# A change to a kernel

A Trainium2 kernel in raw Bass. Each change is traced through the code before it is run; then its result is given, and at the end why.

## The inputs

The reference program's inputs, by name, type and shape:

~~~text
L0_attn_x: float32 [2, 2048, 256]
L0_attn_f_in_w: float32 [1160, 256]
L0_attn_f_conv_w: float32 [640, 4]
L0_attn_f_conv_b: float32 [640]
L0_attn_f_dt_bias: float32 [8]
L0_attn_f_A_log: float32 [8]
L0_attn_f_Dp: float32 [8]
L0_attn_f_norm_w: float32 [512]
L0_attn_f_out_w: float32 [256, 512]
L0_attn_b_in_w: float32 [1160, 256]
L0_attn_b_conv_w: float32 [640, 4]
L0_attn_b_conv_b: float32 [640]
L0_attn_b_dt_bias: float32 [8]
L0_attn_b_A_log: float32 [8]
L0_attn_b_Dp: float32 [8]
L0_attn_b_norm_w: float32 [512]
L0_attn_b_out_w: float32 [256, 512]
L0_ffn_q_w: float32 [256, 256]
L0_ffn_k_w: float32 [256, 256]
L0_ffn_v_w: float32 [256, 256]
L0_ffn_out_w: float32 [256, 256]
L0_ffn_gate_w: float32 [256, 256]
L0_ffn_gate_b: float32 [256]
L0_ffn_scale_w: float32 [16, 16]
L0_ffn_n1_g: float32 [256]
L0_ffn_n1_b: float32 [256]
L0_ffn_n2_g: float32 [256]
L0_ffn_n2_b: float32 [256]
L0_ffn_moe_gate_w: float32 [256, 8]
L0_ffn_moe_gate_b: float32 [8]
L0_ffn_w1: float32 [8, 256, 512]
L0_ffn_b1: float32 [8, 512]
L0_ffn_ln_g: float32 [8, 512]
L0_ffn_ln_b: float32 [8, 512]
L0_ffn_w2: float32 [8, 512, 256]
L0_ffn_b2: float32 [8, 256]
L0_ffn_res_scale: float32 [8]
~~~

## The kernel

This version passes the check below. Parts that the changes do not touch are left out, as marked.

~~~python
from contextlib import ExitStack
import concourse.bass as bass
from concourse import mybir
from concourse.alu_op_type import AluOpType as ALU
F32 = mybir.dt.float32
BF16 = mybir.dt.bfloat16
U32 = mybir.dt.uint32
ACT = mybir.ActivationFunctionType
AX_X = mybir.AxisListType.X
P = 128
BATCH, SEQ, D = 2, 2048, 256
TOK = BATCH * SEQ
NCH = TOK // P
KD = D // P
BLK = 512
CPB = BLK // P
NBLK = TOK // BLK
BPS = SEQ // BLK
DI, NST, NH, HP = 512, 64, 8, 64
CI = DI // P
CX = (DI + 2 * NST) // P
TAPS = 4
EPS = 1e-5
AH, HD = 16, 16
NE, FF = 8, 512
FT = FF // P
class Signal:
    def __init__(self, sem, events, by):
        self.sem, self.events, self.by, self.raised = sem, list(events), by, 0
        self.value = {e: by * (i + 1) for i, e in enumerate(self.events)}
    def up(self, *event):
        e = event[0] if len(event) == 1 else event
        assert self.events[self.raised] == e, (self.events[self.raised], e)
        self.raised += 1
        return self.sem, self.by
    def at(self, *event):
        return self.sem, self.value[event[0] if len(event) == 1 else event]
# ... lines 38 to 42 left out
    def up(self):
        self.n += 1
        return self.sem, 1
    def last(self, back=0):
        return self.sem, self.n - back
# ... lines 48 to 53 left out
    def events(self, name, events):
        return Signal(self.engine(name), events, 1)
    def own(self, name):
        return Own(self.engine(name))
    def dma(self, name, events):
        return Signal(self.nc.alloc_semaphore(name), events, 16)
# ... lines 60 to 63 left out
def heads(ap, n, w):
    return ap.rearrange("p (h q) -> p h q", h=n, q=w)
def over_last(ap, w):
    return ap.unsqueeze(2).to_broadcast([ap.shape[0], ap.shape[1], w])
def over_mid(ap, n):
    return ap.unsqueeze(1).to_broadcast([ap.shape[0], n, ap.shape[1]])
def lagged(stages, n):
    for b in range(n + max(lag for _, lag in stages)):
        for what, lag in stages:
            if 0 <= b - lag < n:
                yield what, b - lag
def var_on_vector(nc, ve, own, src, stat, mv, rstd, n, ready):
# ... lines 76 to 83 left out
            nc.vector.bn_aggr(mv[:, i, :], stat[:, i, :]).then_inc(*own.up())
    ve.wait_ge(*own.last())
# ... lines 86 to 92 stand in the diff
        return ctx.enter_context(nc.psum_tensor(name, shape, dt))
    x = sb("x_in", [P, NCH, D])
# ... lines 95 to 101 left out
    neg_a = sb("neg_a", [P, 2 * NH])
    raw = sb("dt_raw", [P, 2, NCH * NH])
    tmp = sb("dt_tmp", [P, 2, NCH * NH])
    lg = sb("dt_log", [P, 2, NCH * NH])
# ... lines 106 to 136 stand in the diff
        def _(sp_):
            for b in range(NBLK):
                c = slice(b * CPB, (b + 1) * CPB)
                nc.sync.dma_start(x[:, c, :], xv[:, c, :]).then_inc(*x_load[b].up(0))
# ... lines 141 to 155 stand in the diff
            for b, k in turns:
                act.wait_ge(*turned.at(b, k))
                nc.scalar.copy(xnT[:, k, b * BLK:(b + 1) * BLK], tbank[(b * KD + k) % 3][:, :]).then_inc(*x_t.up(b, k))
            act.wait_ge(*dve_steps.at("softplus_in"))
            nc.scalar.activation(tmp[:, :, :], tmp[:, :, :], ACT.Exp).then_inc(*act_steps.up("exp"))
            act.wait_ge(*dve_steps.at("plus_one"))
            nc.scalar.activation(lg[:, :, :], tmp[:, :, :], ACT.Ln).then_inc(*act_steps.up("log"))
            act.wait_ge(*dt_load.all())
# ... lines 164 to 170 stand in the diff
            for what, b in order:
                if what == "turn":
# ... lines 173 to 190 left out
            m.then_inc(*pe_steps.up("dt"))
            pe.wait_ge(*dve_steps.at("tmp"))
            nc.tensor.matmul(flip[:, :], K["flip"], tmp[:, 1, :], start=True, stop=True).then_inc(*pe_steps.up("flip"))
# ... lines 194 to 207 stand in the diff
            nc.vector.tensor_copy(K["identb"], K["ident"])
            nc.vector.memset(K["power"], -0.5)
            nc.vector.memset(K["zeros"], 0.0).then_inc(*loaded["zeros"].up(0))
# ... lines 211 to 225 left out
            bias = [dt_bias[:, d * NH:(d + 1) * NH].unsqueeze(1).to_broadcast([P, NCH, NH]) for d in range(2)]
# ... lines 227 to 230 left out
            nc.vector.tensor_tensor(g3(tmp, 1), dtp[:, :, 1, :], bias[1], ALU.add).then_inc(*dve_steps.up("tmp"))
# ... lines 232 to 239 left out
            nc.vector.tensor_scalar_add(tmp[:, :, :], tmp[:, :, :], 1.0).then_inc(*dve_steps.up("plus_one"))
# ... lines 241 to 245 left out
            for d in range(2):
                v = nc.vector.tensor_tensor(g3(da, d), g3(sp["dt"], d),
                                            neg_a[:, d * NH:(d + 1) * NH].unsqueeze(1).to_broadcast([P, NCH, NH]),
# ... lines 249 to 279 stand in the diff
TILES_AT = [4, 0, 5], [1, 2, 6], [3, 7], [8]
def mamba_order():
    yield from (("project", 0, c) for tiles in TILES_AT for c in tiles)
# ... lines 283 to 286 left out
        last, more, follows = j == CPB - 1, n + 1 < NB, q + 1 < NQ
# ... lines 288 to 309 left out
def starts(q):
    return q % CPB == 0 and BLOCKS[q // CPB][2] == 0
# ... lines 312 to 314 left out
def chunk_at(q):
    n, j = divmod(q, CPB)
    return block_at(n) * CPB + (j if BLOCKS[n][0] == 0 else CPB - 1 - j)
def span(a, width, backward):
# ... lines 319 to 325 stand in the diff
        return ctx.enter_context(nc.psum_tensor(name, shape, dt))
    w_out = [sb(f"w_out{d}", [P, CI, D]) for d in range(2)]
    pre = sb("conv_in", [P, CX, TAPS - 1 + BLK])
# ... lines 329 to 357 stand in the diff
    chunks = lambda what: [q for _, q in of(what)]
    tiles = of("project")
    users = []
    for what, n, x in order:
        if what == "project":
# ... lines 363 to 378 stand in the diff
    s_summed = sems.events("state_summed", chunks("across"))
    mean_summed = sems.events("mean_summed", chunks("project_out"))
    rows_out = sems.events("rows_projected", chunks("project_out"))
    conv_in = sems.events("conv_in_stored", [(n, c) for n, c in tiles if c < CX])
    z_act = sems.events("z_stored_scalar", [(n, c) for n, c in tiles if CX <= c < CX + CI - 1])
    c_spread = sems.events("c_decay_ready", [q for q in chunks("decays_to") if not starts(q)])
    m_exp = sems.events("decay_ready", chunks("decays"))
    bc_ready = sems.events("bc_ready", [n for n, _ in of("silu_x")])
    x_ready = sems.events("x_ready", [n for n, _ in of("silu_x")])
# ... lines 388 to 395 left out
    m_ready = sems.events("m_ready", chunks("products"))
    b_ready = sems.events("b_tok_ready", chunks("products"))
    s_ready = sems.events("state_ready", chunks("across"))
    y_read = sems.events("y_read", chunks("across"))
# ... lines 400 to 405 stand in the diff
    squared = sems.events("squares_ready", chunks("across"))
    rooted = sems.events("rrms_ready", chunks("project_out"))
    own = sems.own("mamba_vector")
# ... lines 409 to 415 left out
    with nc.Block() as block:
        @block.sync
        def _(sp_):
            for d in range(2):
                nc.sync.dma_start(w_out[d][:, :, :], io[f"w_out{d}"]).then_inc(*w_out_load[d].up(0))
            sp_.wait_ge(*loaded["zeros"].at(0))
# ... lines 422 to 429 stand in the diff
                d, sl, ch = BLOCKS[n][0], n % 2, slice(x % CPB * P, (x % CPB + 1) * P)
                q, two = x, x % 2
                if what == "project":
# ... lines 433 to 439 left out
                    col = DI + c * P if c < CX else (c - CX) * P
                    for k in range(KD):
                        m = nc.tensor.matmul(bank[user][:, :], w_in[:, k, col:col + P],
# ... lines 443 to 476 stand in the diff
                        t = nc.tensor.transpose(xt[:, c * P:(c + 1) * P], xs[:, sl, c, ch], K["ident"])
# ... lines 478 to 502 stand in the diff
                    nc.tensor.matmul(bank["mean", q][:, 0:1], sq[:, two, 0, :], K["over_di"], start=True,
                                     stop=True).then_inc(*mean_summed.up(q))
                    if q % (NQ // 2) == 0:
# ... lines 506 to 508 left out
                        m = nc.tensor.matmul(bank["rows", q][:, 0:D], yg[:, two, c, :], w_out[d][:, c, :],
                                             start=(c == 0), stop=(c == CI - 1))
                    m.then_inc(*rows_out.up(q))
        @block.scalar
        def _(act):
            for what, n, x in order:
                d, sl, q, two = BLOCKS[n][0], n % 2, x, x % 2
# ... lines 516 to 522 stand in the diff
                        act.wait_ge(*gated.at((n - 1) * CPB - 1))
                    nc.scalar.copy(zs[:, sl, x - CX, :], bank["tile", n, x][:, :]).then_inc(*z_act.up(n, x))
                if what == "silu_x":
                    act.wait_ge(*conv.at(n, CI))
                    if n >= 2:
                        act.wait_ge(*products_g.at((n - 1) * CPB - 1))
# ... lines 529 to 535 stand in the diff
                    act.wait_ge(*z_act.at(n, CX + CI - 2))
# ... lines 537 to 551 stand in the diff
                    nc.scalar.mul(acc[:, chunk_at(q), :], bank["rows", q][:, 0:D],
                                  rrms[:, two:two + 1]).then_inc(*acc_act.up(q))
        @block.vector
        def _(ve):
# ... lines 556 to 563 left out
            for what, n, x in order:
                d, sl, ch = BLOCKS[n][0], n % 2, slice(x % CPB * P, (x % CPB + 1) * P)
                q, two = x, x % 2
                if what == "project" and x < CX:
# ... lines 568 to 581 stand in the diff
                    if n + 1 < NB:
                        ve.wait_ge(*conv.at(n, c))
                        if BLOCKS[n + 1][2]:
                            h = nc.vector.tensor_copy(pre[:, c, 0:TAPS - 1], pre[:, c, BLK:])
                        else:
                            h = nc.vector.memset(pre[:, c, 0:TAPS - 1], 0.0)
                        h.then_inc(*halo.up(n + 1, c))
                if what == "project" and x == CX + CI - 1:
                    ve.wait_ge(*projected.at(n, x))
                    nc.vector.tensor_copy(zs[:, sl, x - CX, :], bank["tile", n, x][:, :]).then_inc(*z_dve.up(n, x))
                if what == "products":
                    ve.wait_ge(*products_x.at(q))
                    if q >= 2:
                        ve.wait_ge(*x_w.at(q - 2))
# ... lines 596 to 619 stand in the diff
                        ve.wait_ge(*rows_out.at(q - 2))
                        ve.wait_ge(*squared.at(q - 2))
                    ve.wait_ge(*y_read.at(q))
# ... lines 623 to 634 left out
                        nc.vector.scalar_tensor_tensor(acc[:, g, :], bank["rows", q][:, 0:D], rrms[:, two:two + 1],
                                                       acc[:, g, :], ALU.mult, ALU.add).then_inc(*acc_dve.up(q))
        @block.gpsimd
        def _(po):
            for what, n, x in order:
                d, sl, ch = BLOCKS[n][0], n % 2, slice(x % CPB * P, (x % CPB + 1) * P)
                q, two = x, x % 2
                if what == "products":
                    po.wait_ge(*x_dt.at(q))
                    if q >= 2:
                        po.wait_ge(*s_summed.at(q - 2))
                    nc.gpsimd.tensor_tensor(heads(xw[:, two, :], NH, HP), heads(xdt[:, two, :], NH, HP),
# ... lines 647 to 661 stand in the diff
                        po.wait_ge(*mean_summed.at(q - 2))
                    nc.gpsimd.tensor_tensor(sq[:, two, :, :], yg[:, two, :, :], yg[:, two, :, :],
                                            ALU.mult).then_inc(*pool_own.up())
# ... lines 665 to 679 left out
ROWS = TERMS * HD
PIECES = 8
MROWS = 3
HG = 4
# ... lines 684 to 687 left out
GROUPS = [(b, g) for b in range(BATCH) for g in range(NG)]
# ... lines 689 to 692 left out
class Stacks:
    def __init__(self, nc, sems, scope, srcT):
        def sb(name, shape, dt=F32):
            return scope.enter_context(nc.sbuf_tensor(name, shape, dt))[:]
# ... lines 697 to 703 left out
        self.parts = sb("qk_parts", [P, 2, 3, BLK], BF16)
        self.ones = sb("ones_row", [MROWS, P], BF16)
        self.qk_dram = nc.dram_tensor("qk_rows", (2, P, 3, SEQ), BF16, kind="Internal").ap()
        blocks = [(n, s) for n in range(len(GROUPS)) for s in range(SB)]
        halves = [(n, j) for n in range(len(GROUPS)) for j in range(2)]
        self.loaded = sems.dma("w_qk_load", range(2))
        self.one = sems.events("ones_row_ready", [0])
        self.ones_in = sems.dma("ones_fill", [0])
        self.projected = sems.events("qk_projected", blocks)
# ... lines 713 to 720 left out
        self.rest = sems.events("qk_rest", blocks)
# ... lines 722 to 747 left out
        for s, x, _, q in S.blocks(j):
# ... lines 749 to 765 left out
        for s, x, p, _ in S.blocks(j):
# ... lines 767 to 770 left out
        for s, x, p, _ in S.blocks(j):
# ... lines 772 to 782 left out
    (_, x0, _, q0), (_, x1, _, q1) = S.blocks(j)
# ... lines 784 to 793 left out
        for s, x, p, _ in S.blocks(j):
# ... lines 795 to 797 left out
        for s, x, p, _ in S.blocks(j):
# ... lines 799 to 802 left out
    for s, _, p, q in S.blocks(j):
# ... lines 804 to 807 left out
        for kind, row, of in (("q", 0, q), ("k", w, k)):
# ... lines 809 to 817 left out
    for kind, dst, base, part in (("q", S.qs, 0, Q_TERMS[t]), ("k", S.ks, HG * HD, K_TERMS[t])):
        rows = S.qk_dram[slot, base:base + HG * HD, part, :].rearrange("(h r) c -> r h c", h=HG)
        nc.sync.dma_start(dst[t * HD:(t + 1) * HD, slot, :, :], rows).then_inc(*S.stacked[slot].up(n, t, kind))
def residual_and_values(nc, sems, ctx, K, io, mixed, srcT, S, V, src_mv, src_rstd, x1_dram, x1_saved):
    def sb(name, shape, dt=F32):
        return ctx.enter_context(nc.sbuf_tensor(name, shape, dt))
    def ps(name, shape, dt=F32):
        return ctx.enter_context(nc.psum_tensor(name, shape, dt))
# ... lines 826 to 832 left out
    tbank = [ps(f"src_t{i}", [P, BLK]) for i in range(3)]
# ... lines 834 to 836 left out
    flat = S.ks[ROWS:, :, :, :].rearrange("p a h c -> p (a h c)")
# ... lines 838 to 842 left out
        for lag, what in enumerate(("load", "mixed", "residual", "source", "turn", "values")):
# ... lines 844 to 850 left out
    users = [(what, n, j, i) for what, n, j, i in order if what in ("project", "scale")]
    bank = {u: sbank[i % 2] for i, u in enumerate(users)}
    before = {u: users[i - 2] for i, u in enumerate(users) if i >= 2}
    def bank_read(u):
        what, n, j, i = u
# ... lines 856 to 866 left out
    turned = sems.events("src_turned", turns)
# ... lines 868 to 870 left out
    own = sems.own("stage3_vector")
# ... lines 872 to 1025 left out
        for half in range(2):
# ... lines 1027 to 1037 left out
    def sb(name, shape, dt=F32):
        return ctx.enter_context(nc.sbuf_tensor(name, shape, dt))
    def ps(name, shape, dt=F32):
        return ctx.enter_context(nc.psum_tensor(name, shape, dt))
    qs, ks = S.qs, S.ks
    pt = sb("p_exp", [P, 4, 2, BLK])
# ... lines 1044 to 1054 left out
    users = [step for step in order if step[0] in ("max", "turn_rows", "turn_out", *splits)]
    bank = {u: rbank[i % 3] for i, u in enumerate(users)}
    before = {u: users[i - 3] for i, u in enumerate(users) if i >= 3}
# ... lines 1058 to 1077 left out
        what, n, j, i = step
# ... lines 1079 to 1156 left out
                        t = nc.tensor.transpose(bank[step][:, c * P:(c + 1) * P], pvs[:, c * P:(c + 1) * P], K["ident"])
# ... lines 1158 to 1243 left out
    def sb(name, shape, dt=F32):
        return ctx.enter_context(nc.sbuf_tensor(name, shape, dt))
    def ps(name, shape, dt=F32):
        return ctx.enter_context(nc.psum_tensor(name, shape, dt))
# ... lines 1248 to 1250 left out
    gb = sb("gate_b", [P, KD])
# ... lines 1252 to 1262 left out
    logit = sb("logits", [P, NCH, NE])
# ... lines 1264 to 1273 left out
    tbank = [ps(f"o_t{i}", [P, BLK]) for i in range(2)]
# ... lines 1275 to 1280 left out
    halves = [(b, i) for b in range(NBLK) for i in range(2)]
# ... lines 1282 to 1285 left out
    turned = sems.events("heads_turned", halves)
# ... lines 1287 to 1303 left out
    own = sems.own("stage5_vector")
# ... lines 1305 to 1402 left out
            nc.tensor.matmul(ranks[:, 0, :, :].rearrange("p g e -> p (g e)"), K["before"], hf, start=True, stop=True,
                             skip_group_check=True)
            nc.tensor.matmul(ranks[:, 1, :, :].rearrange("p g e -> p (g e)"), K["ones"], hf, start=True, stop=True,
                             skip_group_check=True).then_inc(*pe_rank.up(0))
# ... lines 1407 to 1529 left out
    def sb(name, shape, dt=F32):
        return ctx.enter_context(nc.sbuf_tensor(name, shape, dt))
    def ps(name, shape, dt=F32):
        return ctx.enter_context(nc.psum_tensor(name, shape, dt))
# ... lines 1534 to 1543 left out
    sel = sb("expert_out", [P, 2, D])
# ... lines 1545 to 1569 left out
    own = sems.own("stage6_vector")
# ... lines 1571 to 1608 left out
                        t = nc.tensor.transpose(tb[two][:, k * P:(k + 1) * P], xg[:, s, k * P:(k + 1) * P], K["ident"])
# ... lines 1610 to 1623 left out
                        t = nc.tensor.transpose(gp[two][:, c * P:(c + 1) * P], hb[:, two, c * P:(c + 1) * P], K["ident"])
# ... lines 1625 to 1683 left out
def finish_tokens(nc, sems, ctx, K, io, xr, wsum, pos, from_dram, x1_dram, out, saved):
    def sb(name, shape, dt=F32):
        return ctx.enter_context(nc.sbuf_tensor(name, shape, dt))
    x1 = sb("x1_final", [P, NCH, D])
    sel = sb("selected", [P, NCH, D])
# ... lines 1689 to 1708 left out
    own = sems.own("stage7_vector")
    with nc.Block() as block:
# ... lines 1711 to 1772 left out
        def _(act):
            nc.scalar.dma_start(rowsv[:, :, :], io["n2"]).then_inc(*n2_load.up(0))
            for what, b in order:
                if what in ("center", "last"):
                    i = norm_of[what]
                    act.wait_ge(*shifted[i].at(b))
                    for c in range(CPB):
                        row = sel[:, b * CPB + c, :]
# ... lines 1781 to 1789 stand in the diff
    _at += _w
C_WIDTH = _at
def constants():
# ... lines 1793 to 1795 left out
    t["ident"][i, i] = 1
    t["flip"][i, P - 1 - i] = 1
    t["upto"][:] = i[:, None] <= i[None, :]
# ... lines 1799 to 1816 stand in the diff
        main = sb(ctx, "tokens", [P, NCH, D])
# ... lines 1818 to 1848 stand in the diff
            S = Stacks(nc, sems, att, turned)
            with ExitStack() as stage:
                residual_and_values(nc, sems, stage, K, io, main, turned, S, V, src_mv, src_rstd, x1_dram, x1_saved)
# ... lines 1852 to 1865 left out
def layout(a):
# ... lines 1867 to 1870 left out
    def rows(v):
# ... lines 1872 to 1901 left out
    part = lambda w: w.reshape(NE, -1, P, w.shape[-1]).transpose(0, 2, 1, 3).reshape(NE, P, -1)
# ... lines 1903 to 1911 left out
    io = {n: nc.dram_tensor("in_" + n, v.shape, mybir.dt.from_np(v.dtype), kind="ExternalInput").ap()
          for n, v in arrays.items()}
# ... lines 1914 to 1917 left out
~~~

## The check

Each version is built for the chip and then run in the instruction-level simulator with its race detector on. The run must end, and the outputs must be finite and agree with the reference within bounds. A version can fail by a data race, a semaphore race, a deadlock, NaN or inf, wrong values, a read of memory that it has not written, or a refusal by the build. The simulator fills memory that was never written with NaN and refuses most reads of bytes that still belong to an earlier tile.

## Change 1, to the kernel above

~~~diff
--- before.py
+++ after.py
@@ -86,7 +86,7 @@
     nc.vector.tensor_scalar_add(rstd[:, 0:n], mv[:, 0:n, 1], EPS).then_inc(*ready)
 def rsqrt_on_pool(nc, rstd, power, n, ready):
     nc.gpsimd.tensor_tensor(rstd[:, 0:n], rstd[:, 0:n], power.to_broadcast([P, n]), ALU.pow).then_inc(*ready)
-def norm_and_steps(nc, sems, ctx, K, io, xnT, sp, cb, const_stage, w_in, chan, loaded):
+def norm_and_steps(nc, sems, ctx, K, io, xnT, sp, cum_dram, w_in, chan, loaded):
     def sb(name, shape, dt=F32):
         return ctx.enter_context(nc.sbuf_tensor(name, shape, dt))
     def ps(name, shape, dt=F32):
@@ -106,31 +106,28 @@
     da = sb("dt_a", [P, 2, NCH * NH])
     cum = sb("cum", [P, 2, NCH * NH])
     rest = sb("cum_rest", [P, 2, NCH * NH])
-    parts = sb("cum_parts", [P, 2 * NCH, 3, NH], BF16)
+    cumT = sb("cum_t", [P, 2, KD, P])
     tbank = [ps(f"x_t{i}", [P, BLK]) for i in range(3)]
     dtp = ps("dt_psum", [P, NCH, 2, NH])
     flip = ps("flip_psum", [P, NCH * NH])
     cump = ps("cum_psum", [P, 2, NCH * NH])
     totp = ps("tot_psum", [P, 2, NCH * NH])
-    ctp = ps("cum_t_psum", [3 * NH, 8, P], BF16)[:, :, :]
-    cum_t = [ctp, heads(tbank[0][0:3 * NH, :].bitcast(BF16), 8, P)]
+    cum_t = ps("cum_t_psum", [P, 2, KD, P])
     xv = io["x"].rearrange("b (c p) d -> p (b c) d", p=P)
     flat = lambda t: t[:, :, :].rearrange("p a b -> p (a b)")
     order = list(lagged((("stats", 0), ("turn", 1), ("steps", 2)), NBLK))
     turns = [(b, k) for b in range(NBLK) for k in range(KD)]
     x_load = [sems.dma(f"x_load{b}", [0]) for b in range(NBLK)]
     const_load = sems.dma("const_load", [0])
-    mask_load = sems.dma("mask_load", [0])
     dt_load = sems.dma("dt_load", range(3))
     biased = sems.events("x_variance", range(NBLK))
     rooted = sems.events("x_rstd", range(NBLK))
     normed = sems.events("x_normed_ready", range(NBLK))
     turned = sems.events("x_turned", turns)
     x_t = sems.events("x_t_stored", turns)
-    pe_steps = sems.events("steps_summed", ["dt", "flip", "cum", "tot"] + [("cum_t", i) for i in range(8)])
-    dve_steps = sems.events("steps_on_vector", ["tmp", "softplus_in", "plus_one", "da", "rest", "parts"]
-                            + [("cum_t", i) for i in range(8)])
-    act_steps = sems.events("steps_on_scalar", ["exp", "log", "a", "eto", "etot"])
+    pe_steps = sems.events("steps_summed", ["dt", "flip", "cum", "tot", "cum_t"])
+    dve_steps = sems.events("steps_on_vector", ["tmp", "softplus_in", "plus_one", "da", "cum", "rest", "cum_t"])
+    act_steps = sems.events("steps_on_scalar", ["exp", "log", "a", "eto"])
     own = sems.own("stage1_vector")
     with nc.Block() as block:
         @block.sync
@@ -141,15 +138,12 @@
             for d in range(2):
                 nc.sync.dma_start(chan[d][:, :], io[f"chan{d}"]).then_inc(*loaded["chan"].up(d))
             nc.sync.dma_start(w_in[:, :, :], io["w_in0"]).then_inc(*loaded["w_in"].up(0))
+            sp_.wait_ge(*dve_steps.at("cum_t"))
+            nc.sync.dma_start(cum_dram.rearrange("(a p) t -> p a t", p=P),
+                              cumT[:, :, :, :].rearrange("p d k t -> p (d k) t")).then_inc(*loaded["cum_rows"].up(0))
         @block.scalar
         def _(act):
-            nc.scalar.dma_start(K["all"], io["consts"][:, 0:C_WIDE]).then_inc(*const_load.up(0))
-            nc.scalar.dma_start(const_stage[:, :], io["consts"][:, C_WIDE:C_WIDTH]).then_inc(*mask_load.up(0))
-            act.wait_ge(*mask_load.at(0))
-            for name in C_BF16:
-                o, w = C_AT[name][0] - C_WIDE, C_AT[name][1]
-                rows = P if name == "mask" else 3 * NH
-                nc.scalar.copy(K[name], const_stage[0:rows, o:o + w])
+            nc.scalar.dma_start(K["all"], io["consts"]).then_inc(*const_load.up(0))
             nc.scalar.dma_start(wdt[:, :, :], io["w_dt"]).then_inc(*dt_load.up(0))
             nc.scalar.dma_start(dt_bias[:, :], io["dt_bias"]).then_inc(*dt_load.up(1))
             nc.scalar.dma_start(a_log[:, :], io["a_log"]).then_inc(*dt_load.up(2))
@@ -164,7 +158,10 @@
             nc.scalar.activation(neg_a[:, :], a_log[:, :], ACT.Exp).then_inc(*act_steps.up("a"))
             act.wait_ge(*dve_steps.at("rest"))
             nc.scalar.activation(sp["eto"][:, :, :], rest[:, :, :], ACT.Exp).then_inc(*act_steps.up("eto"))
-            nc.scalar.activation(sp["etot"][:, :, :], totp[:, :, :], ACT.Exp).then_inc(*act_steps.up("etot"))
+            for r in range(2):
+                o = slice(r * NST, (r + 1) * NST)
+                nc.scalar.activation(sp["etot"][o, :, :].rearrange("p d (g j) -> p (d g) j", j=NH // 2),
+                                     flat(totp).rearrange("p (a j r) -> p a j r", j=NH // 2, r=2)[o, :, :, r], ACT.Exp)
         @block.tensor
         def _(pe):
             pe.wait_ge(*const_load.at(0))
@@ -194,14 +191,11 @@
             pe.wait_ge(*dve_steps.at("da"))
             nc.tensor.matmul(flat(cump), K["upto"], flat(da), start=True, stop=True).then_inc(*pe_steps.up("cum"))
             nc.tensor.matmul(flat(totp), K["ones"], flat(da), start=True, stop=True).then_inc(*pe_steps.up("tot"))
-            pe.wait_ge(*dve_steps.at("parts"))
-            for i in range(2 * NCH):
-                if i % 8 == 0 and i >= 16:
-                    pe.wait_ge(*dve_steps.at("cum_t", i // 8 - 2))
-                q = nc.tensor.transpose(cum_t[i // 8 % 2][:, i % 8, :], parts[:, i, :, :].rearrange("p a h -> p (a h)"),
-                                        K["identb"])
-                if i % 8 == 7:
-                    q.then_inc(*pe_steps.up("cum_t", i // 8))
+            pe.wait_ge(*dve_steps.at("cum"))
+            for d in range(2):
+                for k in range(KD):
+                    t = nc.tensor.transpose(cum_t[:, d, k, :], cum[:, d, k * P:(k + 1) * P], K["ident"])
+            t.then_inc(*pe_steps.up("cum_t"))
         @block.vector
         def _(ve):
             ve.wait_ge(*const_load.at(0))
@@ -249,31 +243,20 @@
                                             ALU.mult)
             v.then_inc(*dve_steps.up("da"))
             ve.wait_ge(*pe_steps.at("cum"))
-            nc.vector.tensor_copy(cum[:, :, :], cump[:, :, :]).then_inc(*own.up())
-            ve.wait_ge(*own.last())
+            nc.vector.tensor_copy(cum[:, :, :], cump[:, :, :]).then_inc(*dve_steps.up("cum"))
+            nc.vector.tensor_scalar_mul(sp["ncum"][:, :, :], cump[:, :, :], -1.0)
+            ve.wait_ge(*dve_steps.at("cum"))
             ve.wait_ge(*pe_steps.at("tot"))
             nc.vector.tensor_tensor(rest[:, :, :], totp[:, :, :], cum[:, :, :],
                                     ALU.subtract).then_inc(*dve_steps.up("rest"))
-            pt = lambda i: parts[:, :, i, :]
-            cg = flat(cum).rearrange("p (g h) -> p g h", h=NH)
-            rg = flat(rest).rearrange("p (g h) -> p g h", h=NH)
-            nc.vector.tensor_copy(pt(0), cg).then_inc(*own.up())
-            ve.wait_ge(*own.last())
-            ve.wait_ge(*act_steps.at("eto"))
-            nc.vector.tensor_tensor(rg, cg, pt(0), ALU.subtract).then_inc(*own.up())
-            ve.wait_ge(*own.last())
-            nc.vector.tensor_copy(pt(1), rg).then_inc(*own.up())
-            ve.wait_ge(*own.last())
-            nc.vector.tensor_tensor(pt(2), rg, pt(1), ALU.subtract).then_inc(*dve_steps.up("parts"))
-            for i in range(8):
-                ve.wait_ge(*pe_steps.at("cum_t", i))
-                nc.vector.tensor_copy(heads(sp["cumT"][:, i * 8 * P:(i + 1) * 8 * P], 8, P),
-                                      cum_t[i % 2]).then_inc(*dve_steps.up("cum_t", i))
+            ve.wait_ge(*pe_steps.at("cum_t"))
+            nc.vector.tensor_copy(cumT[:, :, :, :], cum_t[:, :, :, :]).then_inc(*dve_steps.up("cum_t"))
         @block.gpsimd
         def _(po):
             for b in range(NBLK):
                 po.wait_ge(*biased.at(b))
                 rsqrt_on_pool(nc, rstd[:, b * CPB:(b + 1) * CPB], K["power"], CPB, rooted.up(b))
+LARGEST = 3e38
 BLOCKS = [(d, b, j) for d in range(2) for b in range(BATCH) for j in range(BPS)]
 NB = len(BLOCKS)
 NQ = NB * CPB
@@ -319,7 +302,7 @@
     if not backward:
         return slice(a, a + width)
     return slice(a + width - 1, a - 1 if a else None, -1)
-def mamba(nc, sems, ctx, K, io, to_dram, xnT, sp, w_in, chan, loaded, acc):
+def mamba(nc, sems, ctx, K, io, to_dram, cum_dram, xnT, sp, w_in, chan, loaded, acc):
     def sb(name, shape, dt=F32):
         return ctx.enter_context(nc.sbuf_tensor(name, shape, dt))
     def ps(name, shape, dt=F32):
@@ -329,29 +312,31 @@
     xs = sb("x_conv", [P, 2, CI, BLK])
     bc = sb("bc_conv", [P, BLK])
     BT = sb("b_t", [NST, 2, BLK])
-    CT = sb("c_t", [NST, 2, BLK])
+    CT = sb("c_t", [P, 2, BLK])
     zs = sb("z_gate", [P, 2, CI, BLK])
+    xd = sb("x_skip", [P, 2, CI, P])
     ypre = sb("y_pre", [P, 2, CI, P])
     yg = sb("y_gated", [P, 2, CI, P])
     sq = sb("y_squares", [P, 2, CI, P])
+    cum = sb("cum_rows_in", [P, 3, NH * P])
     M = sb("decay", [P, 2, NH * P])
+    gm = sb("cb_masked", [P, 2, P])
     btok = sb("b_tok", [P, 2, NST])
     xdt = sb("x_dt", [P, 2, DI])
     xw = sb("x_w", [P, 2, DI])
-    ce = sb("c_decayed", [NST, 2, NH * P])
-    S = sb("state", [NST, 2, DI])
+    ce = sb("c_decayed", [P, 2, BLK])
+    S = sb("state", [P, 2, DI // 2])
     ms = sb("mean_square", [P, 2])
     rrms = sb("rrms", [P, 2])
-    rot = [ps(f"rot{i}", [P, BLK]) for i in range(2)]
-    Lp = ps("decay_psum", [P, NH * P])
+    rot = [ps(f"rot{i}", [P, BLK]) for i in range(3)]
     gb = ps("gb_psum", [P, BLK])
     xt = ps("xt_psum", [P, BLK])
-    up = ps("state_psum", [NST, BLK])
-    yp = ps("y_psum", [P, BLK])
+    up = ps("state_psum", [P, BLK])
+    yp = [ps(f"y_psum{i}", [P, BLK]) for i in range(2)]
     tap = lambda d, c, i: chan[d][:, c * TAPS + i:c * TAPS + i + 1]
     cbias = lambda d, c: chan[d][:, CX * TAPS + c:CX * TAPS + c + 1]
     o1 = CX * (TAPS + 1)
-    dp = lambda d, c: chan[d][:, o1 + c:o1 + c + 1]
+    dp = lambda d: chan[d][:, o1:o1 + CI]
     nw = lambda d, c: chan[d][:, o1 + CI + c:o1 + CI + c + 1]
     order = list(mamba_order())
     of = lambda *names: [(n, x) for what, n, x in order if what in names]
@@ -363,16 +348,16 @@
             users.append(("tile", n, x))
         if what == "project_out":
             users += [("mean", x), ("rows", x)]
-    bank = {u: rot[i % 2] for i, u in enumerate(users)}
-    before = {u: users[i - 2] for i, u in enumerate(users) if i >= 2}
-    def scan_of(what, d, q, rows=P):
-        g = chunk_at(q)
-        return sp[what][0:rows, d, g * NH:(g + 1) * NH]
+    bank = {u: rot[i % 3] for i, u in enumerate(users)}
+    before = {u: users[i - 3] for i, u in enumerate(users) if i >= 3}
+    halves = [slice(r * NST, (r + 1) * NST) for r in range(2)]
+    def scan_of(what, d, q):
+        g, n = chunk_at(q), NH // 2 if what == "etot" else NH
+        return sp[what][:, d, g * n:(g + 1) * n]
     w_out_load = [sems.dma(f"w_out_load{d}", [0]) for d in range(2)]
     w_in_load = sems.dma("w_in_load1", [0])
     projected = sems.events("projected", tiles)
-    spread = sems.events("decays_spread", [q for q in chunks("decays_to") if not starts(q)])
-    logits = sems.events("decay_logits", chunks("decays"))
+    cum_load = [sems.dma(f"cum_rows_load{i}", range(i, NQ, 3)) for i in range(3)]
     products_g = sems.events("products_cb", chunks("products"))
     products_x = sems.events("x_turned_chunk", chunks("products"))
     y_summed = sems.events("y_summed", chunks("across"))
@@ -400,6 +385,7 @@
     gated = sems.events("y_gated_ready", chunks("across"))
     mean_read = sems.events("mean_read", chunks("project_out"))
     acc_dve = sems.events("rows_added", [q for q in range(NQ) if BLOCKS[q // CPB][0] == 1])
+    skip = sems.events("x_skip_ready", chunks("products"))
     x_w = sems.events("x_w_ready", chunks("products"))
     c_ready = sems.events("c_decayed_ready", [q for q in chunks("products") if not starts(q)])
     s_decayed = sems.events("state_decayed", [q for q in chunks("across") if not starts(q)])
@@ -422,8 +408,16 @@
             for k in range(KD):
                 nc.sync.dma_start(to_dram.rearrange("(t p) (k c) -> p t k c", p=P, k=KD)[:, :, k, :],
                                   over_mid(K["zeros"], TILES)).then_inc(*loaded["zero_rows"].up(k))
-            sp_.wait_ge(*projected.at(NB // 2 - 1, TILES_AT[-1][-1]))
-            nc.sync.dma_start(w_in[:, :, :], io["w_in1"]).then_inc(*w_in_load.up(0))
+            sp_.wait_ge(*loaded["cum_rows"].at(0))
+            for q in range(NQ):
+                g = (BLOCKS[q // CPB][0] * NCH + chunk_at(q)) * NH
+                if q >= 3:
+                    sp_.wait_ge(*m_exp.at(q - 3))
+                if q == NQ // 2:
+                    sp_.wait_ge(*projected.at(NB // 2 - 1, TILES_AT[-1][-1]))
+                    nc.sync.dma_start(w_in[:, :, :], io["w_in1"]).then_inc(*w_in_load.up(0))
+                nc.sync.dma_start(cum[:, q % 3, :], cum_dram[g:g + NH, :].rearrange("h t -> (h t)").unsqueeze(0)
+                                  .to_broadcast([P, NH * P])).then_inc(*cum_load[q % 3].up(q))
         @block.tensor
         def _(pe):
             for what, n, x in order:
@@ -443,34 +437,12 @@
                                              xnT[:, k, span(block_at(n) * BLK, BLK, d)], start=(k == 0),
                                              stop=(k == KD - 1))
                     m.then_inc(*projected.up(n, c))
-                if what == "decays_to":
-                    if q:
-                        pe.wait_ge(*m_exp.at(q - 1))
-                    g = d * NCH + chunk_at(q)
-                    for h in range(NH):
-                        m = nc.tensor.matmul(Lp[:, h * P:(h + 1) * P], K["sel"][:, h * P:(h + 1) * P],
-                                             sp["cumT"][:, g * P:(g + 1) * P], start=(h % CPB == 0), stop=False,
-                                             skip_group_check=True)
-                    if not starts(q):
-                        m.then_inc(*spread.up(q))
-                if what == "decays":
-                    g = d * NCH + chunk_at(q)
-                    if not starts(q):
-                        pe.wait_ge(*c_spread.at(q))
-                    for half in range(2):
-                        to = Lp[:, half * BLK:(half + 1) * BLK]
-                        nc.tensor.matmul(to, sp["cumT"][:, g * P:(g + 1) * P],
-                                         K["negsel"][:, half * BLK:(half + 1) * BLK], start=False, stop=False,
-                                         skip_group_check=True)
-                        m = nc.tensor.matmul(to, K["identb"], K["mask"], start=False, stop=True,
-                                             skip_group_check=True)
-                    m.then_inc(*logits.up(q))
                 if what == "products":
                     if q % CPB == 0:
                         pe.wait_ge(*x_ready.at(n))
                     if q:
                         pe.wait_ge(*b_ready.at(q - 1))
-                    nc.tensor.matmul(gb[:, 0:P], BT[:, sl, ch], CT[:, sl, ch], start=True, stop=True)
+                    nc.tensor.matmul(gb[:, 0:P], BT[:, sl, ch], CT[0:NST, sl, ch], start=True, stop=True)
                     nc.tensor.transpose(gb[:, P:P + NST], BT[:, sl, ch],
                                         K["ident"][0:NST, 0:NST]).then_inc(*products_g.up(q))
                     for c in range(CI):
@@ -478,25 +450,29 @@
                     t.then_inc(*products_x.up(q))
                 if what == "across":
                     pe.wait_ge(*m_ready.at(q))
-                    if q:
-                        pe.wait_ge(*y_read.at(q - 1))
+                    if q >= 2:
+                        pe.wait_ge(*y_read.at(q - 2))
                     for h in range(NH):
                         o = HP * (h % 2)
-                        m = nc.tensor.matmul(yp[o:o + HP, (h // 2) * P:(h // 2 + 1) * P],
+                        m = nc.tensor.matmul(yp[two][o:o + HP, (h // 2) * P:(h // 2 + 1) * P],
                                              xdt[:, two, h * HP:(h + 1) * HP], M[:, two, h * P:(h + 1) * P],
                                              start=(h < 2), stop=starts(q), skip_group_check=True)
                     if not starts(q):
                         pe.wait_ge(*c_ready.at(q))
+                        pe.wait_ge(*s_ready.at(q - 1))
                         for h in range(NH):
-                            o = HP * (h % 2)
-                            m = nc.tensor.matmul(yp[o:o + HP, (h // 2) * P:(h // 2 + 1) * P],
-                                                 S[:, 1 - two, h * HP:(h + 1) * HP], ce[:, two, h * P:(h + 1) * P],
-                                                 start=False, stop=True, skip_group_check=True)
+                            o, j = halves[h % 2], h // 2
+                            m = nc.tensor.matmul(yp[two][o, j * P:(j + 1) * P], S[o, 1 - two, j * HP:(j + 1) * HP],
+                                                 ce[o, two, j * P:(j + 1) * P], start=False, stop=True,
+                                                 skip_group_check=True)
                     m.then_inc(*y_summed.up(q))
                     pe.wait_ge(*b_ready.at(q))
                     pe.wait_ge(*x_w.at(q))
-                    nc.tensor.matmul(up[:, :], btok[:, two, :], xw[:, two, :], start=True,
-                                     stop=True).then_inc(*s_summed.up(q))
+                    for r in range(2):
+                        m = nc.tensor.matmul(up[halves[r], 0:DI // 2], btok[:, two, :],
+                                             xw[:, two, :].rearrange("p (j r c) -> p j r c", r=2, c=HP)[:, :, r, :],
+                                             start=True, stop=True, skip_group_check=True)
+                    m.then_inc(*s_summed.up(q))
                 if what == "project_out":
                     pe.wait_ge(*squared.at(q))
                     pe.wait_ge(*bank_read(before["mean", q]))
@@ -516,7 +492,15 @@
                 if what == "project" and x < CX:
                     act.wait_ge(*projected.at(n, x))
                     act.wait_ge(*halo.at(n, x))
-                    nc.scalar.copy(pre[:, x, TAPS - 1:], bank["tile", n, x][:, :]).then_inc(*conv_in.up(n, x))
+                    nc.scalar.copy(pre[:, x, TAPS - 1:], bank["tile", n, x][:, :])
+                    if x == CI and n >= 1:
+                        act.wait_ge(*bc_ready.at(n - 1))
+                    if x == 0 and n >= 2:
+                        act.wait_ge(*products_x.at((n - 1) * CPB - 1))
+                        act.wait_ge(*skip.at((n - 1) * CPB - 1))
+                    out = xs[:, sl, x, :] if x < CI else bc[:, :]
+                    nc.scalar.activation(out, bank["tile", n, x][:, :], ACT.Identity, bias=cbias(d, x),
+                                         scale=tap(d, x, TAPS - 1)).then_inc(*conv_in.up(n, x))
                 if what == "project" and CX <= x < CX + CI - 1:
                     act.wait_ge(*projected.at(n, x))
                     if n >= 2 and x == CX:
@@ -529,7 +513,8 @@
                     nc.scalar.activation(BT[:, sl, :], bc[0:NST, :], ACT.Silu)
                     if n >= 2:
                         act.wait_ge(*c_ready.at((n - 1) * CPB - 1))
-                    nc.scalar.activation(CT[:, sl, :], bc[NST:P, :], ACT.Silu).then_inc(*bc_ready.up(n))
+                    nc.scalar.activation(CT[0:NST, sl, :], bc[NST:P, :], ACT.Silu)
+                    nc.scalar.activation(CT[NST:P, sl, :], bc[NST:P, :], ACT.Silu).then_inc(*bc_ready.up(n))
                     act.wait_ge(*conv.at(n, CI - 1))
                     nc.scalar.activation(xs[:, sl, :, :], xs[:, sl, :, :], ACT.Silu).then_inc(*x_ready.up(n))
                 if what == "silu_z":
@@ -537,15 +522,23 @@
                     act.wait_ge(*z_dve.at(n, CX + CI - 1))
                     nc.scalar.activation(zs[:, sl, :, :], zs[:, sl, :, :], ACT.Silu).then_inc(*z_ready.up(n))
                 if what == "decays_to" and not starts(q):
-                    act.wait_ge(*spread.at(q))
+                    act.wait_ge(*cum_load[q % 3].at(q))
                     if q >= 2:
                         act.wait_ge(*y_summed.at(q - 2))
-                    nc.scalar.activation(ce[:, two, :], Lp[0:NST, :], ACT.Exp).then_inc(*c_spread.up(q))
+                    for r in range(2):
+                        e = nc.scalar.activation(heads(ce[halves[r], two, :], NH // 2, P),
+                                                 cum[halves[r], q % 3, :].rearrange("p (j r t) -> p j r t", r=2, t=P)
+                                                 [:, :, r, :], ACT.Exp)
+                    e.then_inc(*c_spread.up(q))
                 if what == "decays":
-                    act.wait_ge(*logits.at(q))
+                    act.wait_ge(*cum_load[q % 3].at(q))
                     if q >= 2 and starts(q):
                         act.wait_ge(*y_summed.at(q - 2))
-                    nc.scalar.activation(M[:, two, :], Lp[:, :], ACT.Exp).then_inc(*m_exp.up(q))
+                    for h in range(NH):
+                        t = slice(h * P, (h + 1) * P)
+                        e = nc.scalar.activation(M[:, two, t], cum[:, q % 3, t], ACT.Exp,
+                                                 bias=scan_of("ncum", d, q)[:, h:h + 1])
+                    e.then_inc(*m_exp.up(q))
                 if what == "project_out" and d == 0:
                     act.wait_ge(*rows_out.at(q))
                     act.wait_ge(*rooted.at(q))
@@ -568,14 +561,9 @@
                     c = x
                     out = xs[:, sl, c, :] if c < CI else bc[:, :]
                     ve.wait_ge(*conv_in.at(n, c))
-                    if c == CI and n >= 1:
-                        ve.wait_ge(*bc_ready.at(n - 1))
-                    if c == 0 and n >= 2:
-                        ve.wait_ge(*products_x.at((n - 1) * CPB - 1))
-                    nc.vector.tensor_scalar(out, pre[:, c, TAPS - 1:], tap(d, c, TAPS - 1), cbias(d, c), ALU.mult,
-                                            ALU.add).then_inc(*own.up())
                     for t in range(TAPS - 2, -1, -1):
-                        ve.wait_ge(*own.last())
+                        if t < TAPS - 2:
+                            ve.wait_ge(*own.last())
                         v = nc.vector.scalar_tensor_tensor(out, pre[:, c, t:t + BLK], tap(d, c, t), out, ALU.mult,
                                                            ALU.add)
                         v.then_inc(*(own.up() if t else conv.up(n, c)))
@@ -596,24 +584,27 @@
                         ve.wait_ge(*y_summed.at(q - 2))
                     nc.vector.tensor_tensor(heads(xdt[:, two, :], NH, HP), heads(xt[:, :], NH, HP),
                                             over_last(scan_of("dt", d, q), HP), ALU.mult).then_inc(*x_dt.up(q))
-                    ve.wait_ge(*m_exp.at(q))
-                    mm = heads(M[:, two, :], NH, P)
-                    nc.vector.tensor_tensor(mm, mm, over_mid(gb[:, 0:P], NH), ALU.mult).then_inc(*m_ready.up(q))
+                    nc.vector.tensor_tensor(gm[:, two, :], gb[:, 0:P], K["upto"], ALU.mult).then_inc(*own.up())
                     if q >= 2:
                         ve.wait_ge(*s_summed.at(q - 2))
                     nc.vector.tensor_copy(btok[:, two, :], gb[:, P:P + NST]).then_inc(*b_ready.up(q))
+                    ve.wait_ge(*m_exp.at(q))
+                    ve.wait_ge(*own.last())
+                    mm = heads(M[:, two, :], NH, P)
+                    nc.vector.scalar_tensor_tensor(mm, mm, LARGEST, over_mid(gm[:, two, :], NH), ALU.min,
+                                                   ALU.mult).then_inc(*m_ready.up(q))
                 if what == "across":
                     ve.wait_ge(*s_summed.at(q))
                     if starts(q):
-                        v = nc.vector.tensor_copy(S[:, two, :], up[:, :])
+                        v = nc.vector.tensor_copy(S[:, two, :], up[:, 0:DI // 2])
                     else:
                         ve.wait_ge(*s_decayed.at(q))
-                        v = nc.vector.tensor_tensor(S[:, two, :], up[:, :], S[:, two, :], ALU.add)
+                        v = nc.vector.tensor_tensor(S[:, two, :], up[:, 0:DI // 2], S[:, two, :], ALU.add)
                     v.then_inc(*s_ready.up(q))
-                    for c in range(CI):
-                        v = nc.vector.scalar_tensor_tensor(ypre[:, two, c, :], xs[:, sl, c, ch], dp(d, c),
-                                                           yp[:, c * P:(c + 1) * P], ALU.mult, ALU.add)
-                    v.then_inc(*y_read.up(q))
+                    ve.wait_ge(*y_summed.at(q))
+                    ve.wait_ge(*skip.at(q))
+                    nc.vector.tensor_tensor(ypre[:, two, :, :], heads(yp[two][:, :], CI, P), xd[:, two, :, :],
+                                            ALU.add).then_inc(*y_read.up(q))
                     if q % CPB == 0:
                         ve.wait_ge(*z_ready.at(n))
                     if q >= 2:
@@ -647,15 +638,21 @@
                                             over_last(scan_of("eto", d, q), HP), ALU.mult).then_inc(*x_w.up(q))
                     if not starts(q):
                         po.wait_ge(*c_spread.at(q))
-                        ceh = heads(ce[:, two, :], NH, P)
-                        nc.gpsimd.tensor_tensor(ceh, ceh, over_mid(CT[:, sl, ch], NH),
+                        ceh = heads(ce[:, two, :], NH // 2, P)
+                        nc.gpsimd.tensor_tensor(ceh, ceh, over_mid(CT[:, sl, ch], NH // 2),
                                                 ALU.mult).then_inc(*c_ready.up(q))
+                    if q >= 2:
+                        po.wait_ge(*y_read.at(q - 2))
+                    if q % CPB == 0:
+                        po.wait_ge(*x_ready.at(n))
+                    nc.gpsimd.tensor_tensor(xd[:, two, :, :], xs[:, sl, :, ch], over_last(dp(d), P),
+                                            ALU.mult).then_inc(*skip.up(q))
                 if what == "across":
                     if not starts(q):
                         po.wait_ge(*s_ready.at(q - 1))
                         po.wait_ge(*y_summed.at(q - 1))
-                        nc.gpsimd.tensor_tensor(heads(S[:, two, :], NH, HP), heads(S[:, 1 - two, :], NH, HP),
-                                                over_last(scan_of("etot", d, q, NST), HP),
+                        nc.gpsimd.tensor_tensor(heads(S[:, two, :], NH // 2, HP), heads(S[:, 1 - two, :], NH // 2, HP),
+                                                over_last(scan_of("etot", d, q), HP),
                                                 ALU.mult).then_inc(*s_decayed.up(q))
                     po.wait_ge(*gated.at(q))
                     if q >= 2:
@@ -1781,9 +1778,7 @@
                         v = nc.scalar.activation(row, row, ACT.Identity, bias=shift[:, b % 2, i, c:c + 1],
                                                  scale=rstd[:, b % 2, i, c:c + 1])
                     v.then_inc(*normed[i].up(b))
-C_PARTS = [("ident", P), ("flip", P), ("upto", P), ("ones", P), ("before", P), ("over_di", 1), ("mask", BLK),
-           ("sel", NH * P), ("negsel", NH * P)]
-C_BF16 = ("mask", "sel", "negsel")
+C_PARTS = [("ident", P), ("flip", P), ("upto", P), ("ones", P), ("before", P), ("over_di", 1)]
 C_AT, _at = {}, 0
 for _n, _w in C_PARTS:
     C_AT[_n] = (_at, _w)
@@ -1799,18 +1794,13 @@
     t["ones"][:] = 1
     t["before"][:] = i[:, None] < i[None, :]
     t["over_di"][:] = 1.0 / DI
-    t["mask"][:] = np.tile(np.where(i[:, None] <= i[None, :], 0.0, -1e30), (1, CPB))
-    for part in range(3):
-        for h in range(NH):
-            t["sel"][part * NH + h, h * P:(h + 1) * P] = 1
-    t["negsel"][:] = -t["sel"]
     return np.concatenate([t[n] for n, _ in C_PARTS], axis=1)
-C_WIDE = sum(w for n, w in C_PARTS if n not in C_BF16)
 def build(nc, io, out):
     with ExitStack() as ctx:
         sems = Sems(nc)
         x1_dram = nc.dram_tensor("x1_scratch", (P, NCH, D), F32, kind="Internal").ap()
         to_dram = nc.dram_tensor("expert_rows", (TILES * P, D), F32, kind="Internal").ap()
+        cum_dram = nc.dram_tensor("cum_rows", (2 * NCH * NH, P), F32, kind="Internal").ap()
         from_dram = nc.dram_tensor("expert_results", (TILES * P, D), F32, kind="Internal").ap()
         def sb(scope, name, shape, dt=F32):
             return scope.enter_context(nc.sbuf_tensor(name, shape, dt))
@@ -1818,31 +1808,27 @@
         turned = sb(ctx, "tokens_t", [P, KD, TOK])
         src_mv = sb(ctx, "src_mv", [P, NCH, 2])
         src_rstd = sb(ctx, "src_rstd", [P, NCH])
-        cf = sb(ctx, "const_f32", [P, C_WIDE])
-        K = {n: cf[:, C_AT[n][0]:C_AT[n][0] + C_AT[n][1]] for n, _ in C_PARTS if n not in C_BF16}
+        cf = sb(ctx, "const_f32", [P, C_WIDTH])
+        K = {n: cf[:, C_AT[n][0]:C_AT[n][0] + C_AT[n][1]] for n, _ in C_PARTS}
         K["all"] = cf[:, :]
         K["identb"] = sb(ctx, "const_ident_bf16", [P, P], BF16)[:, :]
         K["power"] = sb(ctx, "minus_half", [P, 1])[:, :]
         K["zeros"] = sb(ctx, "zeros", [P, P])[:, :]
         loaded = {"chan": sems.dma("chan_load", range(2)), "w_in": sems.dma("w_in_load0", [0]),
-                  "zeros": sems.events("zeros_ready", [0]), "zero_rows": sems.dma("zero_rows", range(KD))}
+                  "zeros": sems.events("zeros_ready", [0]), "zero_rows": sems.dma("zero_rows", range(KD)),
+                  "cum_rows": sems.dma("cum_rows_save", [0])}
         x1_saved = sems.dma("x1_save", range(NBLK))
         scattered = sems.dma("scatter", range(NCH))
         saved = [sems.dma(f"expert_save{i}", range(i, TILES, 2)) for i in range(2)]
         with ExitStack() as scan:
-            sp = {n: sb(scan, "scan_" + n, [P, 2, NCH * NH]) for n in ("dt", "eto", "etot")}
-            sp["cumT"] = sb(scan, "scan_cum_t", [3 * NH, 2 * TOK], BF16)
-            cb = sb(scan, "const_bf16", [P, C_WIDTH - C_WIDE], BF16)
-            for name in C_BF16:
-                o = C_AT[name][0] - C_WIDE
-                K[name] = cb[0:P if name == "mask" else 3 * NH, o:o + C_AT[name][1]]
+            sp = {n: sb(scan, "scan_" + n, [P, 2, NCH * NH]) for n in ("dt", "eto", "ncum")}
+            sp["etot"] = sb(scan, "scan_etot", [P, 2, NCH * NH // 2])
             w_in = sb(scan, "w_in", [P, KD, 2 * DI + 2 * NST])
             chan = [sb(scan, f"chan{d}", [P, CX * (TAPS + 1) + 2 * CI]) for d in range(2)]
             with ExitStack() as stage:
-                const_stage = sb(stage, "const_stage", [P, C_WIDTH - C_WIDE])
-                norm_and_steps(nc, sems, stage, K, io, turned, sp, cb, const_stage, w_in, chan, loaded)
+                norm_and_steps(nc, sems, stage, K, io, turned, sp, cum_dram, w_in, chan, loaded)
             with ExitStack() as stage:
-                mamba(nc, sems, stage, K, io, to_dram, turned, sp, w_in, chan, loaded, main)
+                mamba(nc, sems, stage, K, io, to_dram, cum_dram, turned, sp, w_in, chan, loaded, main)
         sems.clear()
         with ExitStack() as att:
             V = sb(att, "values", [P, NCH, AH, VW])
~~~

### Trace

1. The hunks, in order.
- `norm_and_steps` loses the bf16 parts, `const_stage` and the mask load. It gains `cumT [P,2,KD,P]`, PSUM `cum_t`, `sp["ncum"]`, a halved `sp["etot"]` and a DMA to `cum_dram`.
- `mamba` PSUM: `rot` 2 to 3, `yp` 1 to 2, `Lp` dropped. SBUF gains `xd`, `cum` (3 slots) and `gm`; `CT`, `ce`, `S` now span 128 partitions.
- Sync broadcasts `cum` rows, and the `w_in1` load moves into that loop.
- PE drops the decay matmuls. S products use partition halves, and `up` is written in two halves.
- ScalarE does the last convolution tap and the per-head decay exp.
- VectorE masks with `gm`, clamps with `LARGEST`, and adds `xd`.
- Pool makes `xd` and the halved `ce` and `S`.
- Constants shrink, and `build` passes the new names.

2. PSUM. Stage 1 has 3 `tbank`, `dtp`, `flip`, `cump`, `totp` and `cum_t` (2*2*128*4 = 2048 bytes): 8 banks. Mamba has 3 `rot`, `gb`, `xt`, `up` and 2 `yp`: 8 banks. Both fit.

3. SBUF in mamba. Outer buffers: 69,256 bytes. Scan scope: 6144 + 1024 + 9216 + 264 = 16,648. Stage: `w_out` 8192, `pre` 10300, `xs` 16384, `bc` 2048, `BT` and `CT` 8192, `zs` 16384, `xd`/`ypre`/`yg`/`sq` 16384, `cum` 12288, `M` 8192, `gm` 1024, `btok` 512, `xdt`/`xw`/`ce` 12288, `S` 2048, 16 more: 114,252. The sum is 200,156, under about 212,800.

4. Row layout. `cum` column k*128+p of direction d is g*8+h. The transpose puts it on partition p, and `"(a p) t -> p a t"` stores it at row d*256+k*128+p. Sync reads from `g = (d*NCH + chunk)*NH`, 8 rows. For d=1, chunk 31: row (32+31)*8 = 504, last row 511 of 512. Correct.

5. Stage 1 counts. `dve_steps` lists cum, rest, cum_t, and the vector raises them in that order. `ncum` carries no increment, but is read only in the next Block. `totp` for `etot`: ScalarE waits for "rest", which the vector raises after waiting for "tot". The `etot` output on partitions 64..127 takes r=1, so head 2j+r; 64 groups by 4 on both sides. PE's transposes wait for "cum". These close.

6. Does `cumT` outlive its DMA? Its stage scope ends after the Block, while only sync waits on `cum_rows` in mamba. Before it lie `x_in` 32768, `neg_a` 64 and six 2048-byte buffers: offset 45,120 plus the left-out buffers. In mamba, `zs` starts at 45,120 and `cum` at 77,888. Over `cum` the wait orders it; over `zs` it orders those writes that follow a wait on a `cum` load, directly or through another engine. The sizes on lines 95 to 101 and what the Block end waits for are not printed. This stays a risk, not a finding.

7. The cum ring. `cum_load[q % 3]` values: q=0 is 16 on sem 0, q=3 is 32 after `m_exp.at(0)`, q=63 is 16*22 on sem 0. One DMA per semaphore is in flight, as the Trainium skill's page "DMA: Bandwidth & Descriptors" asks. The `ce` reads precede `m_exp` on ScalarE, a strict FIFO. The DRAM read follows `loaded["cum_rows"].at(0)` = 16. Closed.

8. Can the moved `w_in1` load deadlock? At q=32 sync has waited for `m_exp.at(29)`. PE needs the load for project(8,4), placed by `TILES_AT` around block 7's first chunk, q=28. ScalarE's tile copy waits for `projected`. So `decays` of 29 must stand before that project on ScalarE. Lines 288 to 309 hold the placement and are left out. `follows = q + 1 < NQ` shows that each iteration has work for q+1, which would permit it. It is unproved either way.

9. Convolution. ScalarE writes `xs` or `bc` from PSUM with tap 3 and bias, then raises `conv_in`. The `pre` copy ahead of it is on the same queue. The first `xs` tile of a block is x=0, after x=4 in `[4, 0, 5]`; its waits cover the block n-2 readers, PE through `products_x` and Pool through `skip`. For n=2 both are at 3, the last chunk of block 0. The vector starts at t=2 without an own wait, but `conv_in` covers the operand; t=1 and t=0 wait for own. The bank is released by the activation that reads it last.

10. ScalarE now reads `chan` through `tap` and `cbias`, and its printed body has no wait for `loaded["chan"]`. It does wait for `halo.at(0, x)` first. That is raised by the vector in lines 556 to 563, where the vector's `chan` wait would also stand; their order is left out. Pool reads `dp` after `x_dt`, which the vector raises in its order loop.

11. Decay values. M[s,t] = exp(cum[t] - cum[s]), bias `ncum` per partition s. `gm[s,t] = gb * upto` keeps s <= t. For s > t the exponent is positive and may overflow to inf. `ALU.min` with 3e38 comes first, then `ALU.mult` by 0 gives 0. No NaN arises. Whether inf in `M` alone trips the check depends on data and simulator details that are not printed; the design limits it before any later use.

12. `gm` slot reuse: written at q, read by the same engine at q-2, with m_ready waits between. `gb` is released by `b_ready(q)`, after both the `gm` product and the `btok` copy read it. Correct.

13. S halves. Head h=2j+r reads `S[o, 1-two, j*64..]` and `ce[o, two, j*128..]`, both on partitions 64r..64r+63, and writes `yp` partitions 64r. The Trainium skill's PSUM page reports the row-tile collision per bank × quadrant; the r halves write different quadrants. It also quotes a whole-bank warning for different row tiles, so a small doubt stays. `start=(h < 2)` clears each pair of quadrants once; later heads use other columns. In `up` both halves start and stop over their own quadrants. The 4 by 64 moving pattern matches 256 output columns.

14. Reuse of `up`. The old PE waited for `y_read(q-1)`, which followed the vector's read of `up`. Now `s_ready(q-1)` stands only under `if not starts(q)`. At q=16, 32, 48 PE overwrites `up` after `m_ready(q)`, `y_read(q-2)`, `b_ready(q)`, `x_w(q)`. If the vector does products(16) after across(15), `m_ready(16)` closes it. If products run ahead, another path is needed, such as bank reads of `mean` through the rot ring between the two across steps. The order is left out, so no race is shown.

15. `yp` and `xd`. PE at q waits for `y_read(q-2)`, the same slot. The vector waits for `y_summed(q)` and `skip(q)`. Pool waits for `y_read(q-2)` before rewriting `xd` and for `x_ready` at each block's first chunk. `xd` is [P,4,128] = `xs` times D broadcast, the old value. Pool touches no PSUM.

16. `S` and `ce` reuse. `S[:, two]` is rewritten by Pool after `y_summed(q-1)`, whose matmuls read that slot. `ce` waits for `y_summed(q-2)`. `CT[NST:P]` is written from `bc[NST:P]` before `bc_ready`; its rewrite waits for `c_ready`, and the PE reads of `CT[0:NST]` come earlier through the `btok` chain.

17. Weighing. No printed line gives a certain failure; layouts, banks, counts and space agree. The open places are `up` at sequence starts, `w_in1` behind `m_exp(29)`, `cumT` across the scope end, and `chan` on ScalarE, all decided by left-out lines. The riskiest new access, the clamped and masked `M`, is closed by `ALU.min` before `ALU.mult`. The forecast is a pass, with a data race as the next likeliest end.

Verdict before the run: it passes the check (chance of passing: 62 in 100).

### Result

The version produced NaN or inf.

~~~text
NonfiniteError: dt.float32@cum_rows_in_set:[[3072, 128], [1, 128]]_acted has 7454 nonfinite elements, 45.49560546875%
~~~

## Trying a fix

The message names a ScalarE result computed from one head's 128 columns of `cum_rows_in`: row step 3072 is three slots of NH * P = 1024. Of 128 * 128 = 16384 elements, 7454 are nonfinite, 45.4956 percent. That fits below the 8128 elements with s > t. There `ACT.Exp` of cum[t] - cum[s] has a positive exponent, since `da` is negative, and overflows fp32. The change set it off by replacing the mask added before Exp with `bias=scan_of("ncum", d, q)`; `LARGEST` and `gm` act only afterwards, so step 11 closed the point too late. The repair must bound the exponent before Exp. ScalarE can do so alone: Relu of cum[s] - cum[t], then Exp with scale -1, leaving s <= t unchanged. The printed `eto`, `etot` and `ce` exponents are not positive.

~~~diff
--- before.py
+++ after.py
@@ -245,5 +245,5 @@
             ve.wait_ge(*pe_steps.at("cum"))
             nc.vector.tensor_copy(cum[:, :, :], cump[:, :, :]).then_inc(*dve_steps.up("cum"))
-            nc.vector.tensor_scalar_mul(sp["ncum"][:, :, :], cump[:, :, :], -1.0)
+            nc.vector.tensor_copy(sp["cum"][:, :, :], cump[:, :, :])
             ve.wait_ge(*dve_steps.at("cum"))
             ve.wait_ge(*pe_steps.at("tot"))
@@ -368,5 +368,5 @@
     z_act = sems.events("z_stored_scalar", [(n, c) for n, c in tiles if CX <= c < CX + CI - 1])
     c_spread = sems.events("c_decay_ready", [q for q in chunks("decays_to") if not starts(q)])
-    m_exp = sems.events("decay_ready", chunks("decays"))
+    m_exp = sems.events("decay_ready", [e for q in chunks("decays") for e in (("clamped", q), q)])
     bc_ready = sems.events("bc_ready", [n for n, _ in of("silu_x")])
     x_ready = sems.events("x_ready", [n for n, _ in of("silu_x")])
@@ -537,7 +537,9 @@
                     for h in range(NH):
                         t = slice(h * P, (h + 1) * P)
-                        e = nc.scalar.activation(M[:, two, t], cum[:, q % 3, t], ACT.Exp,
-                                                 bias=scan_of("ncum", d, q)[:, h:h + 1])
-                    e.then_inc(*m_exp.up(q))
+                        e = nc.scalar.activation(M[:, two, t], cum[:, q % 3, t], ACT.Relu,
+                                                 bias=scan_of("cum", d, q)[:, h:h + 1], scale=-1.0)
+                    e.then_inc(*m_exp.up("clamped", q))
+                    act.wait_ge(*m_exp.at("clamped", q))
+                    nc.scalar.activation(M[:, two, :], M[:, two, :], ACT.Exp, scale=-1.0).then_inc(*m_exp.up(q))
                 if what == "project_out" and d == 0:
                     act.wait_ge(*rows_out.at(q))
@@ -1822,5 +1824,5 @@
         saved = [sems.dma(f"expert_save{i}", range(i, TILES, 2)) for i in range(2)]
         with ExitStack() as scan:
-            sp = {n: sb(scan, "scan_" + n, [P, 2, NCH * NH]) for n in ("dt", "eto", "ncum")}
+            sp = {n: sb(scan, "scan_" + n, [P, 2, NCH * NH]) for n in ("dt", "eto", "cum")}
             sp["etot"] = sb(scan, "scan_etot", [P, 2, NCH * NH // 2])
             w_in = sb(scan, "w_in", [P, KD, 2 * DI + 2 * NST])
~~~

Relu makes every exponent at most zero, so Exp stays between 0 and 1, and `gm` still zeroes s > t. The wait on `("clamped", q)` orders the read of `M` after all eight writes. `m_exp` now carries two increments per chunk, at most 128, and every wait looks its value up by event. No space or semaphore is added. The remaining risk is a fault hidden so far: `up` at sequence starts, `w_in1`, or `cumT` across the scope end. Chance of passing: 72 in 100.

The patched version passed the check.

The run confirms that the bound before Exp cures the fault; it was not run on a chip. Only ScalarE's per-head Exp straight from `cum`, with its bias `ncum`, is given up: Relu, a wait and a second pass over `M` replace it. `ALU.min` with `LARGEST` stays but is idle, as `M` is at most about 1. VectorE could form the bound instead. "since `da` is negative" rests on left-out lines and the name `neg_a`.

## Why change 1 failed

The rule comes from the check, which fails a version that produces NaN or inf, and from the message, which applies it to the activation's own result: a clamp in a later instruction on VectorE does not count. Before the change, `K["mask"]` (-1e30) was added in PSUM before Exp, so the exponents of s > t were hugely negative.

On a chip (not run) the old order would likely do no harm: inf or a large finite value is clamped to 3e38 and multiplied by a finite `gm`, which is 0 there. The ScalarE page of the Trainium skill lets exp return +Inf for +Inf; what the function gives for large finite input is left open here.

The trace in hindsight. Step 11 went wrong. It found that the exponent "may overflow to inf", then closed on "the design limits it before any later use", as if only consumers mattered. The stated check lists NaN or inf as a failure of its own, and `ACT.Exp` into `M` is a completed write before `ALU.min` reads it. Step 17 repeats the error when it calls `M` "closed by `ALU.min` before `ALU.mult`". The constant `LARGEST = 3e38` itself says that inf is expected, and the deleted mask shows that the first kernel avoided it before Exp. Calling the question data-dependent left it without an estimate, though s > t is nearly half of each tile and each step adds decay.

Step 12 names the wrong guard: no printed vector line waits on `m_ready`. The reuse of `gm` is covered by `ve.wait_ge(*y_summed.at(q - 2))`, since PE raises that after waiting for `m_ready`. Step 16 also names a wrong guard: `c_ready(q)` does not follow the `btok` copy of q. The PE reads of `CT[0:NST]` are covered by `act.wait_ge(*products_g.at((n - 1) * CPB - 1))`, which ScalarE passes earlier in `silu_x`.

The open doubts of steps 6, 8, 10 and 14 rest on left-out lines. The patched version adds no buffer and leaves the `w_in1` load behind `m_exp.at(29)`, and its passing run shows none of them failing in the simulator. The space and bank sums recount correctly.

To carry over. When a mask moves from before an Exp to after it, bound the exponent of the masked-out elements at the Exp itself: under a check of the activation's own result, a later clamp or multiply by zero comes too late.
